# A change to a kernel

A Trainium2 kernel in raw Bass. Each change is traced through the code before it is run; then its result is given, and at the end why.

## The inputs

From the reference program:

~~~python
kernel_name = 'mk_decoder_postln_d2_seqx_r8_b80cb1'
~~~

The reference program's inputs, by name, type and shape:

~~~text
x: float32 [8, 128, 256]
ctx_2048: float32 [8, 128, 256]
L0_attn_qkv_w: float32 [768, 256]
L0_attn_qkv_b: float32 [768]
L0_attn_gate_w: float32 [256, 256]
L0_attn_gate_b: float32 [256]
L0_attn_proj_w: float32 [256, 256]
L0_attn_proj_b: float32 [256]
L0_attn_norm_w: float32 [256]
L0_xattn_ssm_kernel: float32 [16, 256]
L0_xattn_D: float32 [16]
L0_ffn_gate_weight: float32 [8, 256]
L0_ffn_gate_up_weights: float32 [8, 352, 256]
L0_ffn_down_weights: float32 [8, 256, 176]
L0_ffn_shared_gate_up: float32 [704, 256]
L0_ffn_shared_down: float32 [256, 352]
L1_attn_Wq: float32 [256, 2048]
L1_attn_bq: float32 [2048]
L1_attn_Wk: float32 [256, 128]
L1_attn_bk: float32 [128]
L1_attn_Wv: float32 [256, 128]
L1_attn_bv: float32 [128]
L1_attn_Wo: float32 [2048, 256]
L1_attn_bo: float32 [256]
L1_xattn_Wq: float32 [256, 256]
L1_xattn_Wk: float32 [256, 256]
L1_xattn_Wv: float32 [256, 256]
L1_ffn_Wr: float32 [256, 1]
L1_ffn_br: float32 [1]
L1_ffn_W1: float32 [256, 1024]
L1_ffn_b1: float32 [1024]
L1_ffn_W2: float32 [1024, 256]
L1_ffn_b2: float32 [256]
~~~

## The kernel

This version passes the check below. Parts that the changes do not touch are left out, as marked.

~~~python
from contextlib import ExitStack
import numpy as np
import concourse.bass as bass
from concourse import mybir
ALU = mybir.AluOpType
ACT = mybir.ActivationFunctionType
AX = mybir.AxisListType
F32 = mybir.dt.float32
BF16 = mybir.dt.bfloat16
U32 = mybir.dt.uint32
I32 = mybir.dt.int32
P = 128
B, T, C = 8, 128, 256
KC = C // P
PAIRS = B // 2
LN_EPS = 1e-5
RMS_EPS = 1e-6
QMAX = 127.0
TINY = 1e-5
ROUND = 12582912.0
H0, D0 = 16, 16
HS, DS = 16, 8
NE, FE = 8, 176
FSH = 352
NF = NE * FE + FSH
NFT = -(-NF // P)
H1, D1 = 16, 128
H2, D2 = 32, 8
DFF = 1024
NFF = DFF // P
TOPK = 16
PAD = 32
CONSTS = {"ident": 128, "ones": 128, "before": 128, "iota": 128, "causal": 128, "cos": 128,
          "sin": 128, "minus_half": 64, "rms_eps": 64, "ln_eps": 1, "minus_one": 1,
          "euler": 8, "first_slot": 8}
CONST_AT = {}
# ... lines 37 to 40 left out
NCONST = _at
def build(nc, a):
    ctx = ExitStack()
    with ctx:
        def sb(name, shape, dt=F32):
            return ctx.enter_context(nc.sbuf_tensor(name, shape, dt))
        def sem(name):
            return ctx.enter_context(nc.semaphore(name))
        def rows(name, n):
            return a[name].rearrange("(o n) -> o n", o=1).broadcast_to([P, n])
        PS = ctx.enter_context(nc.psum_tensor("PS", [P, 8, 512], F32))
        def bank(p, k):
            return PS[:, 4 * p + k, :]
        X = sb("X", [P, B, C])
# ... lines 55 to 64 left out
        CT = sb("CT", [P, 2, KC, P])
# ... lines 66 to 73 left out
        Y = big[:, :].rearrange("p (l b n) -> p l b n", l=2, b=B)
        off = [0]
        def late(n):
            off[0] += n
            return big[:, off[0] - n:off[0]]
# ... lines 79 to 93 left out
        R = sb("R", [P, 2, C])
        XT = sb("XT", [P, 2, KC, P])
        WK = [sb(f"WK{i}", [P, 2, 2048]) for i in range(4)]
# ... lines 97 to 120 left out
        def cst(name, n=None):
            lo, hi = CONST_AT[name]
            return const[:, lo:hi if n is None else lo + n]
# ... lines 124 to 146 left out
        S = {f"{stage}_{n}": sem(f"{stage}_{n}") for stage, text in names.items() for n in text.split()}
        def nth(j, p, per=1, k=1, before=0):
            return j * (2 * per) + (p * per + k + before)
        def staggered(eng, turn):
            turn((0, 0), None)
            turn((0, 1), (0, 0))
            with eng.Fori(1, PAIRS) as j:
                turn((j, 0), (j - 1, 1))
                turn((j, 1), (j, 0))
            turn(None, (PAIRS - 1, 1))
        def staggered3(eng, turn):
            turn((0, 0), None, None)
            turn((0, 1), (0, 0), None)
            with eng.Fori(1, PAIRS) as j:
                turn((j, 0), (j - 1, 1), (j - 1, 0))
                turn((j, 1), (j, 0), (j - 1, 1))
            turn(None, (PAIRS - 1, 1), (PAIRS - 1, 0))
            turn(None, None, (PAIRS - 1, 1))
        w = WK[0][:, :, :].rearrange("p a b -> p (a b)")
        F = {"diag": w[:, 0:1024].rearrange("p (b n) -> p b n", b=B),
# ... lines 167 to 180 left out
        HEADS_A_TURN = HS // PAIRS
        toep = WK[3][:, :, 1280:1536]
        def conv_kv_tile(c, l):
            return WK[0][:, c % 2, 1024 + l * 512:1536 + l * 512]
        def head(j, c, before=0):
            return j * HEADS_A_TURN + (c + 1 + before)
        def conv_products(eng, j, c, l):
            h = ctxT[:, :, l, :].rearrange("p b (h i) -> p b h i", i=DS)[:, :, j * HEADS_A_TURN + c, :]
            out = conv_kv_tile(c, l).rearrange("p (b i k) -> p b i k", b=B, i=DS)
            return eng.tensor_tensor(out, h.unsqueeze(3).broadcast_to([P, B, DS, DS]),
                                     h.unsqueeze(2).broadcast_to([P, B, DS, DS]), ALU.mult)
        def qk_products(eng, p, half):
            qkv = WK[0][:, p, 0:3 * C].rearrange("p (n h d) -> p n h d", n=3, h=H0)
            hs = slice(half * H0 // 2, (half + 1) * H0 // 2)
            return eng.tensor_tensor(WK[1 + half][:, p, :].rearrange("p (h g d) -> p h g d", h=H0 // 2, g=H0),
                                     qkv[:, 0, hs, :].unsqueeze(2).broadcast_to([P, H0 // 2, H0, D0]),
                                     qkv[:, 1, :, :].unsqueeze(1).broadcast_to([P, H0 // 2, H0, D0]), ALU.mult)
        def pv_products(eng, p, half):
            e = probs(p).rearrange("p (h g) -> p h g", h=H0)
            v = WK[0][:, p, 2 * C:3 * C].rearrange("p (g d) -> p d g", g=H0)
            hs = slice(half * H0 // 2, (half + 1) * H0 // 2)
            return eng.tensor_tensor(WK[1 + half][:, p, :].rearrange("p (h d g) -> p h d g", h=H0 // 2, d=D0),
                                     e[:, hs, :].unsqueeze(2).broadcast_to([P, H0 // 2, D0, H0]),
                                     v.unsqueeze(1).broadcast_to([P, H0 // 2, D0, H0]), ALU.mult)
        def att_q(p):
            return WK[3][:, p, 768:768 + C // 2].bitcast(BF16)
        def probs(p):
            return WK[3][:, p, 0:H0 * H0]
        def PT3(p, i):
            return WK[2][:, p, i * 512:(i + 1) * 512]
        late2 = gu_w[:, :, :].rearrange("p k n -> p (k n)")
        def ET(p, i):
            return late2[:, (4 * p + i) * 512:(4 * p + i + 1) * 512]
        def OT(p):
            return late2[:, 4096 + p * 1024:4096 + (p + 1) * 1024]
        def VP(p):
            return WK[3][:, p, 0:H2 * PAD].rearrange("p (h d) -> p h d", d=PAD)
# ... lines 218 to 224 left out
                             (qkv_b, rows("qkv_b", 3 * C)), (proj_b, rows("proj_b", C)),
                             (norm_w, rows("norm_w", C))):
                sp.dma_start(dst, src).then_inc(w0_in, 16)
            for p in range(2):
                sp.sem_inc(x_free[p], 1)
            for s in range(5):
                if s == 1:
                    for dst, src in ((gu_w[:, :, :], a["gu_w"]), (w2, a["w2"])):
                        sp.dma_start(dst, src).then_inc(w2_in, 16)
                    sp.wait_ge(S["A_deq"], B)
                    sp.wait_ge(conv_kv, HS)
                    sp.dma_start(down_w, a["down_w"]).then_inc(w2_in, 16)
                if s == 2:
                    sp.wait_ge(S["B_g"], 2 * B)
                    for dst, src in ((wq, a["wq"]), (wkv, a["wkv"]), (wo, a["wo"]), (bq, rows("bq", H1 * D1)),
                                     (bkv, rows("bkv", 2 * D1)), (bo, rows("bo", C))):
                        sp.dma_start(dst, src).then_inc(w3_in, 16)
                    for dst, src in ((xwq, a["xwq"]), (xwkv, a["xwkv"])):
                        sp.dma_start(dst, src).then_inc(w4_in, 16)
                    for dst, src in ((wr, rows("wr", C)), (br, rows("br", 1)), (b1, a["b1"]),
                                     (w1, a["w1"]), (b2, rows("b2", C))):
                        sp.dma_start(dst, src).then_inc(w5_in, 16)
                with sp.Fori(PAIRS * s + 1, PAIRS * (s + 1) + 1) as n:
                    for p in range(2):
                        b = n * 2 + (p - 2 * PAIRS * s - 2)
                        if s:
                            sp.wait_ge(normed, n * 2 + (p - 2 * PAIRS * s - 2 + 1 + B * (s - 1) + 2))
                            src = X[:, b, :]
                        else:
                            src = a["x"][b, :, :]
                        sp.wait_ge(x_free[p], n)
                        sp.dma_start(Xc[:, p, :], src).then_inc(x_in[p], 16)
                        if s == 0:
                            for c in (2 * p, 2 * p + 1):
                                h = n * HEADS_A_TURN + (c - HEADS_A_TURN)
                                sp.wait_ge(conv_mm, n * HEADS_A_TURN + (c + 1 - HEADS_A_TURN))
                                sp.dma_start(toep[:, c % 2, :], a["toep"][h, :, :]).then_inc(toep_in[c % 2], 16)
                        if s == 4:
                            sp.wait_ge(S["E_qkv"], n * 2 + (p - 2 * PAIRS * s - 2 + 1))
                            sp.dma_start(CT[:, p, :, :], a["ctxT"][:, b, :, :]).then_inc(ctx_in[p], 16)
            for b in range(B):
                sp.wait_ge(S["F_out"], b + 1)
                sp.dma_start(a["out"][b, :, :], X[:, b, :]).then_inc(S["F_rest"], 16)
            sp.wait_ge(S["F_rest"], 16 * B)
        @block.gpsimd
        def _(pool):
            def norm_tail(j, p, s):
                pool.wait_ge(stats, nth(j, p, before=B * s))
                pool.tensor_tensor(ve[:, p, :], mv[:, p, 1:2], cst("ln_eps"), ALU.add)
                pool.drain()
                pool.tensor_tensor(rstd[:, p, :], ve[:, p, :], cst("minus_half", 1), ALU.pow)
                pool.drain()
                pool.tensor_scalar(R[:, p, :], R[:, p, :], mv[:, p, 0:1], rstd[:, p, :], ALU.subtract, ALU.mult)
                pool.drain()
                pool.tensor_copy(X[:, j * 2 + p, :], R[:, p, :]).then_inc(normed, 1)
            pool.wait_ge(const_in, 48)
            def conv_heads(j, cs):
                for c in cs:
                    pool.wait_ge(conv_mm, head(j, c))
                    conv_products(pool, j, c, 0)
                    conv_products(pool, j, c, 1).then_inc(conv_kv, 1)
            def ln_factors(j, p, s):
                pool.wait_ge(stats, nth(j, p, before=B * s))
                pool.tensor_tensor(ve[:, p, :], mv[:, p, 1:2], cst("ln_eps"), ALU.add)
                pool.tensor_tensor(nmean[:, p, :], mv[:, p, 0:1], cst("minus_one"), ALU.mult)
                pool.drain()
                pool.tensor_tensor(rstd[:, p, :], ve[:, p, :], cst("minus_half", 1), ALU.pow)
                pool.drain()
                pool.tensor_tensor(shift[:, p, :], nmean[:, p, :], rstd[:, p, :], ALU.mult).then_inc(ln_scale, 1)
            def turn(new, old, older):
                if new:
                    j, p = new
                    conv_heads(j, (2 * p, 2 * p + 1))
                if old:
                    j, p = old
                    pool.wait_ge(S["A_exp"], nth(j, p))
                    pv_products(pool, p, 1).then_inc(S["A_pv_hi"], 1)
                if older:
                    ln_factors(*older, 0)
                if new:
                    j, p = new
                    pool.wait_ge(S["A_deq"], nth(j, p))
                    qk_products(pool, p, 1).then_inc(S["A_qk_hi"], 1)
                if old:
                    j, p = old
                    pool.wait_ge(S["A_ss"], nth(j, p))
                    pool.tensor_tensor(rms[:, p, 0:1], sm[:, p, 4:5], cst("minus_half", 1), ALU.pow).then_inc(S["A_rms"], 1)
            staggered3(pool, turn)
            def turn(new, old):
                if old:
                    ln_factors(*old, 1)
            staggered(pool, turn)
            pool.wait_ge(normed, 2 + 2 * B)
            def turn(new, old):
                if new:
                    p = new[1]
                    pool.wait_ge(S["C_dl"], nth(*new))
                    pool.tensor_tensor(ex[:, p, :], cst("euler"), dl[:, p, :], ALU.pow).then_inc(S["C_ex"], 1)
                if old:
                    norm_tail(*old, 2)
            staggered(pool, turn)
            def rotate_half(j, p):
                q = WK[0][:, p, :].rearrange("p (h t d) -> p h t d", h=H1, t=2)
                o = WK[1][:, p, :].rearrange("p (h t d) -> p h t d", h=H1, t=2)
                sin = cst("sin").rearrange("p (t d) -> p t d", t=2)
                for i in range(4):
                    pool.wait_ge(S["D_qb"], nth(j, p, 4, i + 1))
                    hs = slice(4 * i, 4 * i + 4)
                    for t in range(2):
                        last = pool.tensor_tensor(o[:, hs, t, :], q[:, hs, 1 - t, :],
                                                  sin[:, t:t + 1, :].broadcast_to([P, 4, D1 // 2]), ALU.mult)
                    last.then_inc(S["D_half"], 1)
            def divide(j, p):
                e = WK[1][:, p, :].rearrange("p (h k) -> p h k", h=H1)
                for i in range(4):
                    hs = slice(4 * i, 4 * i + 4)
                    pool.wait_ge(S["D_rsum"], nth(j, p, 4, i + 1))
                    pool.tensor_tensor(e[:, hs, :], e[:, hs, :], rec[:, p, hs].unsqueeze(2).broadcast_to([P, 4, T]), ALU.mult)\
                        .then_inc(S["D_pn"], 1)
            def turn(new, old):
                if old:
                    divide(*old)
                if new:
                    rotate_half(*new)
                if old:
                    norm_tail(*old, 3)
            staggered(pool, turn)
            with pool.Fori(0, PAIRS) as j:
                for p in range(2):
                    norm_tail(j, p, 4)
            pool.wait_ge(S["F_stats"], B)
            pool.tensor_scalar(F["ve"], F["mv"][:, :, 1], LN_EPS, None, ALU.add)
            pool.drain()
            pool.tensor_tensor(F["rstd"], F["ve"], cst("minus_half", B), ALU.pow).then_inc(S["F_rstd"], 1)
        @block.vector
        def _(dve):
            def ln_stats(j, p, s):
                dve.drain()
                dve.bn_stats(st[:, p, :], R[:, p, :])
                dve.drain()
                dve.bn_aggr(mv[:, p, :], st[:, p, :]).then_inc(stats, 1)
            def r_free(j, p, s):
                dve.wait_ge(normed, nth(j, p, before=B * s))
            def quantise(j, p, src, dst, scale, wcol):
                dve.tensor_reduce(sm[:, p, scale:scale + 1], src, AX.X, ALU.max, apply_absolute_value=True)
                dve.drain()
                dve.tensor_scalar(sm[:, p, scale:scale + 1], sm[:, p, scale:scale + 1], TINY, None, ALU.max)
                dve.drain()
                dve.reciprocal(sm[:, p, 3:4], sm[:, p, scale:scale + 1])
                dve.tensor_scalar(sm[:, p, scale + 1:scale + 2], sm[:, p, scale:scale + 1], wsc[:, wcol:wcol + 1],
                                  1.0 / QMAX, ALU.mult, ALU.mult)
                dve.drain()
                dve.tensor_scalar(XN_q[:, p, :], src, sm[:, p, 3:4], QMAX, ALU.mult, ALU.mult)
                dve.drain()
                return dve.tensor_scalar(dst, XN_q[:, p, :], ROUND, -ROUND, ALU.add, ALU.add)
            XN_q = WK[3][:, :, 1024:1280]
            dve.wait_ge(const_in, 48)
            dve.tensor_copy(ident_bf[:, :], ident)
            dve.tensor_copy(causal_bf[:, :], cst("causal")).then_inc(bf_made, 1)
            dve.wait_ge(w0_in, 80)
            dve.tensor_reduce(wsc[:, 0:1], qkv_w, AX.XY, ALU.add, apply_absolute_value=True)
            dve.tensor_reduce(wsc[:, 1:2], proj_w, AX.XY, ALU.add, apply_absolute_value=True).then_inc(w_abs, 1)
            dve.wait_ge(w_abs_sum, 1)
            dve.tensor_scalar(wsc[:, 2:3], bank(1, 3)[:, 0:1], 1.0 / (3 * C * C), TINY, ALU.mult, ALU.max)
            dve.tensor_scalar(wsc[:, 3:4], bank(1, 3)[:, 1:2], 1.0 / (C * C), TINY, ALU.mult, ALU.max)
            dve.drain()
            def conv_taps(j, cs):
                for c in cs:
                    dve.wait_ge(toep_in[c % 2], j * 32 + (16 * (c // 2) + 16))
                    dve.scalar_tensor_tensor(toep[:, c % 2, 0:P], ident, d_skip[:, bass.ds(j * HEADS_A_TURN + c, 1)],
                                             toep[:, c % 2, 0:P], ALU.mult, ALU.add).then_inc(conv_w, 1)
            def quantise_x(j, p):
                dve.wait_ge(x_in[p], j * 16 + 16)
                quantise(j, p, Xc[:, p, :], xq[:, p, :], 0, 2).then_inc(S["A_xq"], 1)
            def dequantise(j, p):
                dve.wait_ge(S["A_qkv"], nth(j, p))
                dve.scalar_tensor_tensor(WK[0][:, p, 0:2 * C], bank(p, 1), sm[:, p, 1:2], qkv_b[:, 0:2 * C],
                                         ALU.mult, ALU.add)
                dve.scalar_tensor_tensor(WK[0][:, p, 2 * C:3 * C], bank(p, 2)[:, 0:C], sm[:, p, 1:2],
                                         qkv_b[:, 2 * C:3 * C], ALU.mult, ALU.add).then_inc(S["A_deq"], 1)
                dve.drain()
            def qk_sums(j, p):
                qk_products(dve, p, 0)
                dve.drain()
                dve.tensor_reduce(probs(p)[:, 0:P], WK[1][:, p, :].rearrange("p (n d) -> p n d", d=D0), AX.X, ALU.add)
            def less_max(j, p):
                dve.wait_ge(S["A_qk"], nth(j, p))
                e = probs(p).rearrange("p (h g) -> p h g", h=H0)
                score = (e[:, 0:H0 // 2, :], bank(p, 2)[:, C:C + P].rearrange("p (h g) -> p h g", g=H0))
                for half in (1, 0):
                    dve.tensor_reduce(mx[:, p, half * H0 // 2:(half + 1) * H0 // 2], score[half], AX.X, ALU.max)
                dve.drain()
                for half in range(2):
                    hs = slice(half * H0 // 2, (half + 1) * H0 // 2)
                    last = dve.tensor_tensor(e[:, hs, :], score[half], mx[:, p, hs].unsqueeze(2).broadcast_to([P, H0 // 2, H0]),
                                             ALU.subtract)
                last.then_inc(S["A_sub"], 1)
            def start_residual(j, p, bias):
                r_free(j, p, 0)
                dve.tensor_tensor(R[:, p, :], Xc[:, p, :], bias, ALU.add).then_inc(x_free[p], 1)
            def weighted_v(j, p):
                dve.wait_ge(S["A_exp"], nth(j, p))
                pv_products(dve, p, 0).then_inc(S["A_pv_lo"], 1)
                dve.tensor_reduce(nmx[:, p, :], probs(p).rearrange("p (h g) -> p h g", h=H0), AX.X, ALU.add)
                dve.drain()
                dve.reciprocal(rec[:, p, 0:H0], nmx[:, p, :])
                dve.drain()
            def attended(j, p):
                att = WK[3][:, p, 512:512 + C]
                dve.wait_ge(S["A_att"], nth(j, p))
                dve.tensor_tensor(att.rearrange("p (h d) -> p h d", d=D0),
                                  bank(p, 1)[:, 0:C].rearrange("p (h d) -> p h d", d=D0),
                                  rec[:, p, 0:H0].unsqueeze(2).broadcast_to([P, H0, D0]), ALU.mult)
                dve.drain()
                dve.tensor_tensor_reduce(XN_q[:, p, :], att, att, 1.0 / C, RMS_EPS, ALU.mult, ALU.add, sm[:, p, 4:5])\
                    .then_inc(S["A_ss"], 1)
            def quantise_att(j, p):
                att = WK[3][:, p, 512:512 + C]
                dve.wait_ge(S["A_rms"], nth(j, p))
                dve.scalar_tensor_tensor(att, att, rms[:, p, 0:1], norm_w, ALU.mult, ALU.mult)
                dve.drain()
                quantise(j, p, att, att_q(p), 5, 3).then_inc(S["A_xq2"], 1)
            def residual(j, p):
                dve.wait_ge(S["A_y"], nth(j, p))
                dve.scalar_tensor_tensor(R[:, p, :], bank(p, 2)[:, 0:C], sm[:, p, 6:7], R[:, p, :], ALU.mult, ALU.add)
                ln_stats(j, p, 0)
            def turn(new, old, older):
                if new:
                    quantise_x(*new)
                if older:
                    residual(*older)
                if old:
                    less_max(*old)
                if new:
                    conv_taps(new[0], (2 * new[1], 2 * new[1] + 1))
                if old:
                    weighted_v(*old)
                if new:
                    dequantise(*new)
                    qk_sums(*new)
                    start_residual(*new, proj_b)
                if old:
                    attended(*old)
                    quantise_att(*old)
            staggered3(dve, turn)
            dve.wait_ge(conv_out, 2 + 2 * HS)
            def gate(j, p):
                dve.wait_ge(S["B_xT"], nth(j, p))
                for l in range(2):
                    dve.tensor_tensor(WK[0][:, p, l * 1024:(l + 1) * 1024].rearrange("p (i h j) -> p h i j", i=DS, j=DS),
                                      Y[:, l, j * 2 + p, :].rearrange("p (h i j) -> p h i j", i=DS, j=DS),
                                      bank(p, 0)[:, l * P:(l + 1) * P].rearrange("p (h i) -> p h i", i=DS)
                                      .unsqueeze(3).broadcast_to([P, HS, DS, DS]), ALU.mult)\
                        .then_inc(S["B_g"], 1)
                r_free(j, p, 1)
                dve.tensor_copy(R[:, p, :], Xc[:, p, :]).then_inc(x_free[p], 1)
                dve.drain()
            def residual(j, p):
                dve.wait_ge(S["B_o"], nth(j, p))
                dve.tensor_tensor(R[:, p, :], bank(p, 1)[:, 0:C], R[:, p, :], ALU.add)
                ln_stats(j, p, 1)
            def turn(new, old):
                if new:
                    gate(*new)
                if old:
                    residual(*old)
            staggered(dve, turn)
            NU = NE + 1
            def unit(p, e):
                n = NE + 2 * FE if e == 0 else 2 * FE
                return bank(p, e % 4)[:, n - 2 * FE:n]
            def route(j, p):
                dve.wait_ge(S["C_gu"], nth(j, p, NU, 1))
                dve.tensor_copy(lg[:, p, :], bank(p, 0)[:, 0:NE])
                dve.drain()
                dve.max(top[:, p, :], lg[:, p, :])
                dve.drain()
                dve.tensor_scalar(dl[:, p, :], lg[:, p, :], top[:, p, 0:1], None, ALU.subtract).then_inc(S["C_dl"], 1)
                dve.max_index(topi[:, p, :], top[:, p, :], lg[:, p, :])
                dve.drain()
                dve.tensor_copy(topf[:, p, :], topi[:, p, :])
                dve.drain()
                dve.tensor_scalar(chosen[:, p, :], cst("iota", NE), topf[:, p, 0:1], None, ALU.is_equal)
                dve.drain()
                dve.scalar_tensor_tensor(chosen[:, p, :], cst("iota", NE), topf[:, p, 1:2], chosen[:, p, :],
                                         ALU.is_equal, ALU.add)
                r_free(j, p, 2)
                dve.tensor_copy(R[:, p, :], Xc[:, p, :]).then_inc(x_free[p], 1)
                dve.wait_ge(S["C_ex"], nth(j, p))
                dve.reduce_sum(sm[:, p, 0:1], ex[:, p, :], axis=AX.X)
                dve.drain()
                dve.reciprocal(sm[:, p, 1:2], sm[:, p, 0:1])
                dve.drain()
                dve.scalar_tensor_tensor(cw[:, p, :], ex[:, p, :], sm[:, p, 1:2], chosen[:, p, :], ALU.mult, ALU.mult)
                dve.drain()
            def activate(j, p):
                for e in range(NU):
                    dve.wait_ge(S["C_silu"], nth(j, p, NU, e + 1))
                    if e < NE:
                        i = dve.scalar_tensor_tensor(WK[1][:, p, e * FE:(e + 1) * FE], WK[0][:, p, e * FE:(e + 1) * FE],
                                                     cw[:, p, e:e + 1], unit(p, e)[:, FE:2 * FE], ALU.mult, ALU.mult)
                    else:
                        i = dve.tensor_tensor(WK[1][:, p, NE * FE:NF], WK[0][:, p, NE * FE:NF],
                                              bank(p, 1)[:, 0:FSH], ALU.mult)
                    i.then_inc(S["C_act"], 1)
            def residual(j, p):
                dve.wait_ge(S["C_y"], nth(j, p))
                dve.tensor_tensor(R[:, p, :], bank(p, 0)[:, 0:C], R[:, p, :], ALU.add)
                ln_stats(j, p, 2)
            def turn(new, old):
                if new:
                    route(*new)
                if old:
                    residual(*old)
                if new:
                    activate(*new)
# ... lines 541 to 570 left out
            def row_max(j, p):
                for i in range(4):
                    hs = slice(4 * i, 4 * i + 4)
                    dve.wait_ge(S["D_s"], nth(j, p, 4, i + 1))
                    dve.tensor_reduce(mx[:, p, hs], bank(p, (i + 1) % 4).rearrange("p (g t) -> p g t", g=4), AX.X, ALU.max)
                    dve.drain()
                    dve.tensor_scalar(nmx[:, p, hs], mx[:, p, hs], -(D1 ** -0.5), None, ALU.mult).then_inc(S["D_max"], 1)
            def one_over_sum(j, p):
                for i in range(4):
                    hs = slice(4 * i, 4 * i + 4)
                    dve.wait_ge(S["D_exp"], nth(j, p, 4, i + 1))
                    dve.reciprocal(rec[:, p, hs], msq[:, p, hs]).then_inc(S["D_rsum"], 1)
            def copy_pT(j, p):
                for i in range(2, 4):
                    dve.wait_ge(S["D_pT"], nth(j, p, 4, i + 1))
                    dve.tensor_copy(PT3(p, i), bank(p, (i + 1) % 4)).then_inc(S["D_pT_sv"], 1)
            def copy_o(j, p):
                for i in range(2, 4):
                    dve.wait_ge(S["D_o"], nth(j, p, 4, i + 1))
                    dve.tensor_copy(WK[0][:, p, i * 512:(i + 1) * 512], bank(p, (i + 1) % 4)).then_inc(S["D_o_sv"], 1)
            def residual(j, p):
                dve.wait_ge(S["D_y"], nth(j, p))
                dve.tensor_tensor(R[:, p, :], bank(p, 1)[:, 0:C], R[:, p, :], ALU.add)
                ln_stats(j, p, 3)
            def turn(new, old):
                if old:
                    row_max(*old)
                    one_over_sum(*old)
                if new:
                    bias(*new)
                if old:
                    copy_pT(*old)
                if new:
                    rotate(*new, (0, 1))
                if old:
                    copy_o(*old)
                if new:
                    rotate(*new, (2, 3))
                if old:
                    residual(*old)
# ... lines 611 to 642 left out
            def residual(j, p):
                dve.wait_ge(S["E_o"], nth(j, p))
                o = PS[:, 4 * p + 2:4 * p + 4, :].rearrange("p k (h d) -> p (k h) d", d=PAD)
                dve.reciprocal(rec[:, p, 0:H2], o[:, :, D2])
                dve.drain()
                att = WK[3][:, p, H2 * PAD:H2 * PAD + C]
                dve.tensor_tensor(att.rearrange("p (h d) -> p h d", d=D2), o[:, :, 0:D2],
                                  rec[:, p, 0:H2].unsqueeze(2).broadcast_to([P, H2, D2]), ALU.mult)
                dve.drain()
                dve.tensor_tensor(R[:, p, :], R[:, p, :], att, ALU.add)
                ln_stats(j, p, 4)
            def turn(new, old):
                if new:
                    normalise_qk(*new)
                if old:
                    residual(*old)
# ... lines 659 to 670 left out
            dve.wait_ge(S["F_row"], 1)
            dve.tensor_reduce(F["max"], row, AX.X, ALU.max)
            for b in range(B):
                dve.tensor_scalar(F["tmp"][:, b, :], row[:, b, :], F["logit"][:, b:b + 1], 0.0, ALU.is_gt, ALU.add,
                                  accum_out=F["above"][:, b:b + 1])
            dve.drain()
            for b in range(B):
                dve.scalar_tensor_tensor(F["tmp"][:, b, :], row[:, b, :], F["logit"][:, b:b + 1], cst("before"),
                                         ALU.is_equal, ALU.mult, accum_out=F["tied"][:, b:b + 1])
            dve.drain()
            dve.tensor_tensor(F["rank"], F["above"], F["tied"], ALU.add)
            dve.tensor_tensor(F["e"], F["logit"], F["max"], ALU.subtract).then_inc(S["F_rank"], 1)
            dve.drain()
            dve.tensor_scalar(F["keep"], F["rank"], float(TOPK), None, ALU.is_lt)
            dve.tensor_scalar(F["far"], F["rank"], float(TOPK), 1000.0, ALU.is_ge, ALU.mult)
            dve.tensor_tensor(F["slot"], F["rank"], cst("first_slot"), ALU.add)
            dve.drain()
            dve.tensor_tensor(F["slot"], F["slot"], F["far"], ALU.add)
            dve.drain()
            for b in range(B):
                last = dve.tensor_scalar(F["pick"][:, b, :], cst("iota"), F["slot"][:, b:b + 1], None, ALU.is_equal)
            last.then_inc(S["F_pick"], 1)
            dve.wait_ge(S["F_ew"], 1)
            dve.tensor_tensor(F["e"], F["e"], F["keep"], ALU.mult).then_inc(S["F_keep"], 1)
            dve.wait_ge(S["F_esum"], 1)
            dve.reciprocal(F["esum"], PS[:, 7, 0:B])
            dve.drain()
            dve.tensor_tensor(F["w"], F["e"], F["esum"], ALU.mult)
            dve.tensor_scalar(F["R"], X[:, :, :], 2.0, None, ALU.mult)
            dve.wait_ge(S["F_pickT"], 1)
            dve.tensor_copy(F["pickT"].rearrange("p b n -> p (b n)"), PS[:, 4:6, :].rearrange("p k n -> p (k n)"))\
                .then_inc(S["F_pickT_sb"], 1)
            dve.wait_ge(S["F_down"], 1)
            dve.tensor_tensor(F["ol"], PS[:, 6, 0:C], b2, ALU.add).then_inc(S["F_ol"], 1)
            for b in range(B):
                dve.wait_ge(S["F_back"], b + 1)
                dve.scalar_tensor_tensor(F["R"][:, b, :], PS[:, b % 4, 0:C], F["w"][:, b:b + 1],
                                         F["R"][:, b, :], ALU.mult, ALU.add)
                dve.drain()
                dve.bn_stats(F["st"][:, b, :], F["R"][:, b, :])
                dve.drain()
                dve.bn_aggr(F["mv"][:, b, :], F["st"][:, b, :]).then_inc(S["F_stats"], 1)
            dve.wait_ge(S["F_rstd"], 1)
            for b in range(B):
                dve.tensor_scalar(X[:, b, :], F["R"][:, b, :], F["mv"][:, b, 0:1], F["rstd"][:, b:b + 1],
                                  ALU.subtract, ALU.mult).then_inc(S["F_out"], 1)
        @block.scalar
        def _(act):
            def copy(dst, src):
                return act.activation(dst, src, ACT.Copy)
            act.sem_inc(conv_out, 2)
            act.sem_inc(normed, 2)
            def normalise(j, p, s):
                act.wait_ge(ln_scale, nth(j, p, before=B * s))
                act.activation(X[:, j * 2 + p, :], R[:, p, :], ACT.Identity, bias=shift[:, p, :], scale=rstd[:, p, :])\
                    .then_inc(normed, 1)
            def conv_copies(j, cs):
                for c in cs:
                    for l in range(2):
                        act.wait_ge(conv_half if l == 0 else conv_mm, head(j, c, before=2 * l))
                        copy(Y[:, l, :, :].rearrange("p b (h n) -> p b h n", h=HS)[:, :, j * HEADS_A_TURN + c, :],
                             bank(l, 3).rearrange("p (b n) -> p b n", b=B)).then_inc(conv_out, 1)
            act.wait_ge(w0_in, 80)
            act.activation(qkv_sign, qkv_w, ACT.Sign)
            act.activation(proj_sign, proj_w, ACT.Sign).then_inc(w_signed, 1)
            def copy_xqT(j, p, made, copied):
                act.wait_ge(made, nth(j, p))
                copy(xqT[:, p, :, :].rearrange("p k t -> p (k t)"),
                     bank(p, 0 if made is S["A_xqT"] else 1)[:, 0:P].bitcast(BF16)).then_inc(copied, 1)
            def turn(new, old, older):
                if new:
                    copy_xqT(*new, S["A_xqT"], S["A_xqT_sb"])
                if old:
                    j, p = old
                    act.wait_ge(S["A_sub"], nth(j, p))
                    act.activation(probs(p), probs(p), ACT.Exp, scale=D0 ** -0.5).then_inc(S["A_exp"], 1)
                if new:
                    j, p = new
                    conv_copies(j, (2 * p, 2 * p + 1))
                if older:
                    normalise(*older, 0)
                if old:
                    copy_xqT(*old, S["A_xq2T"], S["A_xq2T_sb"])
            staggered3(act, turn)
            def turn(new, old):
                if old:
                    normalise(*old, 1)
            staggered(act, turn)
            def xt_copy(j, p, stage):
                act.wait_ge(S[f"{stage}_xT"], nth(j, p))
                copy(XT[:, p, :, :].rearrange("p k t -> p (k t)"), bank(p, 0)[:, 0:C]).then_inc(S[f"{stage}_xT_sb"], 1)
            NU = NE + 1
            def silu(j, p, units):
                for e in units:
                    act.wait_ge(S["C_gu"], nth(j, p, NU, e + 1))
                    n = FE if e < NE else FSH
                    at = NE if e == 0 else 0
                    act.activation(WK[0][:, p, e * FE:e * FE + n], bank(p, e % 4)[:, at:at + n], ACT.Silu).then_inc(S["C_silu"], 1)
            def copy_aT(j, p):
                for i in range(4):
                    act.wait_ge(S["C_aT"], nth(j, p, 4, i + 1))
                    if i < 3:
                        last = copy(WK[2][:, p, i * 512:(i + 1) * 512], bank(p, i))
                    else:
                        copy(WK[2][:, p, 1536:1664], bank(p, 3)[:, 0:P])
                        last = copy(WK[2][0:NF - 13 * P, p, 1664:1792], bank(p, 3)[0:NF - 13 * P, P:2 * P])
                last.then_inc(S["C_aT_sb"], 1)
            def turn(new, old):
                if new:
                    xt_copy(*new, "C")
                if old:
                    copy_aT(*old)
                if new:
                    act.wait_ge(S["C_dl"], nth(*new))
                    silu(*new, range(NU))
            staggered(act, turn)
            def copy_kT(j, p):
                act.wait_ge(S["D_qkT"], nth(j, p, 5, 1))
                copy(WK[3][:, p, 512:512 + P], bank(p, 0)[:, 0:P]).then_inc(S["D_qkT_sb"], 1)
            def copy_qT(j, p):
                for i in range(4):
                    act.wait_ge(S["D_qkT"], nth(j, p, 5, i + 2))
                    copy(WK[2][:, p, i * 512:(i + 1) * 512], bank(p, (i + 1) % 4)).then_inc(S["D_qkT_sb"], 1)
            def exponentials(j, p):
                for i in range(4):
                    act.wait_ge(S["D_max"], nth(j, p, 4, i + 1))
                    for n in range(4):
                        h = 4 * i + n
                        last = act.activation(WK[1][:, p, h * T:(h + 1) * T], bank(p, (i + 1) % 4)[:, n * T:(n + 1) * T],
                                              ACT.Exp, bias=nmx[:, p, h:h + 1], scale=D1 ** -0.5,
                                              accum_out=msq[:, p, h:h + 1])
                    last.then_inc(S["D_exp"], 1)
            def copy_pT(j, p):
                for i in range(2):
                    act.wait_ge(S["D_pT"], nth(j, p, 4, i + 1))
                    copy(PT3(p, i), bank(p, i + 1)).then_inc(S["D_pT_sa"], 1)
            def copy_o(j, p):
                for i in range(2):
                    act.wait_ge(S["D_o"], nth(j, p, 4, i + 1))
                    copy(WK[0][:, p, i * 512:(i + 1) * 512], bank(p, i + 1)).then_inc(S["D_o_sa"], 1)
            def turn(new, old):
                if new:
                    xt_copy(*new, "D")
                if old:
                    exponentials(*old)
                if old:
                    copy_pT(*old)
                if new:
                    copy_kT(*new)
                if old:
                    copy_o(*old)
                if new:
                    copy_qT(*new)
            staggered(act, turn)
            act.wait_ge(pads_clear, 1)
            def squares(j, p):
                act.wait_ge(S["E_qkv"], nth(j, p, before=2))
                act.activation(WK[2][:, p, 0:512], bank(p, 1), ACT.Square, scale=D2 ** -0.5)
                copy(VP(p)[:, :, 0:D2],
                     bank(p, 2)[:, 0:C].rearrange("p (h d) -> p h d", d=D2)).then_inc(S["E_sq"], 1)
            def copy_qkT(j, p):
                for i in range(4):
                    act.wait_ge(S["E_qkT"], nth(j, p, 4, i + 1))
                    last = copy(ET(p, i), bank(p, i))
                last.then_inc(S["E_qkT_sb"], 1)
            def exponentials(j, p, rd):
                for n in range(4 * rd, 4 * rd + 4):
                    act.wait_ge(S["E_s"], nth(j, p, 8, n + 1))
                    act.activation(WK[1 + n // 4][:, p, (n % 4) * 512:(n % 4 + 1) * 512], bank(p, n % 4), ACT.Exp,
                                   scale=D2 ** -0.5).then_inc(S["E_exp"], 1)
            def copy_oT(j, p):
                for i in range(2):
                    act.wait_ge(S["E_oT"], nth(j, p, 2, i + 1))
                    copy(OT(p)[:, i * 512:(i + 1) * 512], bank(p, i)).then_inc(S["E_oT_sb"], 1)
            def turn(new, old):
                if new:
                    xt_copy(*new, "E")
                if old:
                    exponentials(*old, 0)
                if new:
                    squares(*new)
                if old:
                    exponentials(*old, 1)
                if new:
                    copy_qkT(*new)
                if old:
                    copy_oT(*old)
# ... lines 858 to 862 left out
                last = copy(F["gath"][:, k, :], PS[:, 2 + k, 0:P])
            last.then_inc(S["F_gath_sb"], 1)
            act.wait_ge(w5_in, 80)
            for f in range(NFF):
                act.wait_ge(S["F_up"], f + 1)
                act.activation(F["hid"][:, f, :], PS[:, f % 4, 0:P], ACT.Gelu,
                               bias=b1[:, f:f + 1]).then_inc(S["F_gelu"], 1)
        @block.tensor
        def _(pe):
            def turn_x(j, p, s, stage):
                pe.wait_ge(x_in[p], j * 16 + (s * 64 + 16))
                for k in range(KC):
                    last = pe.transpose(bank(p, 0)[:, k * P:(k + 1) * P], Xc[:, p, k * P:(k + 1) * P], ident)
                last.then_inc(S[f"{stage}_xT"], 1)
            pe.sem_inc(conv_mm, 2)
            pe.sem_inc(S["E_qkv"], 2)
            pe.wait_ge(const_in, 48)
            pe.wait_ge(bf_made, 1)
            pe.wait_ge(w_abs, 1)
            pe.matmul(bank(1, 3)[:, 0:2], ones, wsc[:, 0:2], start=True, stop=True).then_inc(w_abs_sum, 1)
            def conv_heads(j, cs):
                for c in cs:
                    near, far = toep[:, c % 2, 0:P], toep[:, c % 2, P:2 * P]
                    pe.wait_ge(conv_w, head(j, c))
                    pe.wait_ge(conv_kv, head(j, c))
                    pe.wait_ge(conv_out, j * (2 * HEADS_A_TURN) + (2 * c + 1))
                    pe.matmul(bank(0, 3), near, conv_kv_tile(c, 0), start=True, stop=True).then_inc(conv_half, 1)
                    pe.wait_ge(conv_out, j * (2 * HEADS_A_TURN) + (2 * c + 2))
                    pe.matmul(bank(1, 3), near, conv_kv_tile(c, 1), start=True, stop=False)
                    pe.matmul(bank(1, 3), far, conv_kv_tile(c, 0), start=False, stop=True).then_inc(conv_mm, 1)
            pe.wait_ge(w_signed, 1)
            def transpose_xq(j, p, xq_p, k0, made, done):
                pe.wait_ge(made, nth(j, p))
                for k in range(KC):
                    last = pe.transpose(bank(p, k0)[:, 0:P].bitcast(BF16)[:, k * P:(k + 1) * P], xq_p[:, k * P:(k + 1) * P], ident_bf[:, :])
                last.then_inc(done, 1)
            def qkv(j, p):
                pe.wait_ge(S["A_xqT_sb"], nth(j, p))
                for n, (lo, hi) in enumerate(((0, 512), (512, 768))):
                    for k in range(KC):
                        last = pe.matmul(bank(p, 1 + n)[:, 0:hi - lo], xqT[:, p, k, :], qkv_sign[:, k, lo:hi],
                                         start=(k == 0), stop=(k == KC - 1))
                last.then_inc(S["A_qkv"], 1)
            def pv_sums(j, p):
                for half, made in enumerate((S["A_pv_lo"], S["A_pv_hi"])):
                    pe.wait_ge(made, nth(j, p))
                    for g in range(H0):
                        last = pe.matmul(bank(p, 1)[:, half * P:(half + 1) * P], ident,
                                         WK[1 + half][:, p, :].rearrange("p (n g) -> p g n", g=H0)[:, g, :],
                                         start=(g == 0), stop=(g == H0 - 1))
                last.then_inc(S["A_att"], 1)
            def qk_sums(j, p):
                pe.wait_ge(S["A_qk_hi"], nth(j, p))
                for d in range(D0):
                    last = pe.matmul(bank(p, 2)[:, C:C + P], ident,
                                     WK[2][:, p, :].rearrange("p (n d) -> p d n", d=D0)[:, d, :],
                                     start=(d == 0), stop=(d == D0 - 1))
                last.then_inc(S["A_qk"], 1)
            def project(j, p):
                pe.wait_ge(S["A_xq2T_sb"], nth(j, p))
                for k in range(KC):
                    last = pe.matmul(bank(p, 2)[:, 0:C], xqT[:, p, k, :], proj_sign[:, k, :], start=(k == 0), stop=(k == KC - 1))
                last.then_inc(S["A_y"], 1)
            def turn(new, old, older):
                if new:
                    transpose_xq(*new, xq[:, new[1], :], 0, S["A_xq"], S["A_xqT"])
                if older:
                    pe.wait_ge(stats, nth(*older))
                if new:
                    qkv(*new)
                    conv_heads(new[0], (2 * new[1], 2 * new[1] + 1))
                if old:
                    pv_sums(*old)
                if new:
                    qk_sums(*new)
                if old:
                    transpose_xq(*old, att_q(old[1]), 1, S["A_xq2"], S["A_xq2T"])
                    project(*old)
            staggered3(pe, turn)
            def gated_sums(j, p):
                for l in range(2):
                    pe.wait_ge(S["B_g"], nth(j, p, 2, l + 1))
                    for i in range(DS):
                        c = l * 1024 + i * P
                        last = pe.matmul(bank(p, 1)[:, l * P:(l + 1) * P], WK[0][:, p, c:c + P], ident,
                                         start=(i == 0), stop=(i == DS - 1))
                last.then_inc(S["B_o"], 1)
            def turn(new, old):
                if new:
                    turn_x(*new, 1, "B")
                if old:
                    gated_sums(*old)
            staggered(pe, turn)
            NU = NE + 1
            pe.wait_ge(w2_in, 48)
            def gates(j, p, units):
                for e in units:
                    lo = NE + e * 2 * FE if e else 0
                    hi = NE + (e + 1) * 2 * FE
                    if e >= 4:
                        pe.wait_ge(S["C_act"], nth(j, p, NU, e - 3))
                    for k in range(KC):
                        last = pe.matmul(bank(p, e % 4)[:, 0:hi - lo], XT[:, p, k, :], gu_w[:, k, lo:hi],
                                         start=(k == 0), stop=(k == KC - 1))
                    last.then_inc(S["C_gu"], 1)
            def shared_gates(j, p):
                pe.wait_ge(S["C_act"], nth(j, p, NU, 6))
                for n in range(2):
                    c = NE + 2 * FE * NE + n * FSH
                    for k in range(KC):
                        last = pe.matmul(bank(p, n)[:, 0:FSH], XT[:, p, k, :], gu_w[:, k, c:c + FSH],
                                         start=(k == 0), stop=(k == KC - 1))
                last.then_inc(S["C_gu"], 1)
            def transpose_act(j, p):
                pe.wait_ge(S["C_act"], nth(j, p, NU, NU))
                for i in range(4):
                    for f in range(4 * i, min(4 * i + 4, NFT)):
                        w = min(P, NF - f * P)
                        last = pe.transpose(bank(p, i)[0:w, (f % 4) * P:(f % 4 + 1) * P], WK[1][:, p, f * P:f * P + w], ident)
                    last.then_inc(S["C_aT"], 1)
            def project_down(j, p):
                pe.wait_ge(S["C_aT_sb"], nth(j, p))
                for f in range(NFT):
                    w = min(P, NF - f * P)
                    last = pe.matmul(bank(p, 0)[:, 0:C], WK[2][0:w, p, f * P:(f + 1) * P], down_w[0:w, f, :],
                                     start=(f == 0), stop=(f == NFT - 1))
                last.then_inc(S["C_y"], 1)
            def turn(new, old):
                if new:
                    pe.wait_ge(stats, nth(new[0] - 1, new[1], before=2 * B))
                    turn_x(*new, 2, "C")
                if old:
                    transpose_act(*old)
                if new:
                    pe.wait_ge(S["C_xT_sb"], nth(*new))
                    gates(*new, (0,))
                if old:
                    project_down(*old)
                if new:
                    gates(*new, range(1, NE))
                    shared_gates(*new)
            staggered(pe, turn)
            pe.wait_ge(w3_in, 96)
            def keys_values(j, p):
                pe.wait_ge(S["D_xT_sb"], nth(j, p))
                for k in range(KC):
                    last = pe.matmul(bank(p, 0)[:, 0:2 * D1], XT[:, p, k, :], wkv[:, k, :], start=(k == 0), stop=(k == KC - 1))
                last.then_inc(S["D_kv"], 1)
            def queries(j, p):
# ... lines 1012 to 1019 left out
            def transpose_k(j, p):
                pe.wait_ge(S["D_qb"], nth(j, p, 4, 4))
                pe.transpose(bank(p, 0)[:, 0:P], WK[3][:, p, 0:D1], ident).then_inc(S["D_qkT"], 1)
# ... lines 1023 to 1041 left out
            def transpose_p(j, p):
                for i in range(4):
                    pe.wait_ge(S["D_pn"], nth(j, p, 4, i + 1))
                    for n in range(4):
                        c = (4 * i + n) * T
                        last = pe.transpose(bank(p, (i + 1) % 4)[:, n * T:(n + 1) * T], WK[1][:, p, c:c + T], ident)
                    last.then_inc(S["D_pT"], 1)
            def heads_out(j, p):
                for i in range(4):
                    pe.wait_ge(S["D_pT_sa" if i < 2 else "D_pT_sv"], nth(j, p, 2, i % 2 + 1))
                    pe.matmul(bank(p, (i + 1) % 4), WK[3][:, p, D1:2 * D1], PT3(p, i), start=True, stop=True).then_inc(S["D_o"], 1)
            def project(j, p):
                for i in range(4):
                    pe.wait_ge(S["D_o_sa" if i < 2 else "D_o_sv"], nth(j, p, 2, i % 2 + 1))
                    for h in range(4 * i, 4 * i + 4):
                        last = pe.matmul(bank(p, 1)[:, 0:C], WK[0][:, p, h * T:(h + 1) * T], wo[:, h, :],
                                         start=(h == 0), stop=(h == H1 - 1))
                last.then_inc(S["D_y"], 1)
            def turn(new, old):
                if new:
                    turn_x(*new, 3, "D")
                if old:
                    scores(*old)
                if new:
                    keys_values(*new)
                    queries(*new)
                if old:
                    transpose_p(*old)
                if new:
                    transpose_k(*new)
                if old:
                    heads_out(*old)
                if new:
                    transpose_q(*new, range(4))
                if old:
                    project(*old)
# ... lines 1078 to 1086 left out
            def queries(j, p):
                pe.wait_ge(S["E_xT_sb"], nth(j, p))
                for k in range(KC):
                    last = pe.matmul(bank(p, 1)[:, 0:C], XT[:, p, k, :], xwq[:, k, :], start=(k == 0), stop=(k == KC - 1))
                last.then_inc(S["E_qkv"], 1)
# ... lines 1092 to 1115 left out
            def transpose_o(j, p):
                for i in range(2):
                    pe.wait_ge(S["E_oT_sb"], nth(j, p, 2, i + 1))
                    for g in range(4):
                        last = pe.transpose(bank(p, 2 + i)[:, g * P:(g + 1) * P], OT(p)[:, (4 * i + g) * P:(4 * i + g + 1) * P], ident)
                last.then_inc(S["E_o"], 1)
            def turn(new, old):
                if new:
                    turn_x(*new, 4, "E")
                if old:
                    pe.wait_ge(S["E_qkT_sb"], nth(*old))
                    scores(*old, 0)
                if new:
                    keys_values(*new)
                    queries(*new)
                if old:
                    scores(*old, 1)
                    heads_out(*old, 0)
                if new:
                    transpose_qk(*new)
                if old:
                    heads_out(*old, 1)
                    transpose_o(*old)
# ... lines 1139 to 1173 left out
def constants():
    c = np.zeros((P, NCONST), np.float32)
    def put(name, value):
        c[:, CONST_AT[name][0]:CONST_AT[name][1]] = value
# ... lines 1178 to 1185 left out
    put("cos", np.tile(np.cos(ang), (1, 2)))
# ... lines 1187 to 1194 left out
def kernel(**inputs):
# ... lines 1196 to 1198 left out
    def tiles(w):
        n = -(-w.shape[0] // P)
        if n * P != w.shape[0]:
            w = np.concatenate([w, np.zeros((n * P - w.shape[0], w.shape[1]), w.dtype)])
        return w.reshape(n, P, -1).transpose(1, 0, 2)
# ... lines 1204 to 1234 left out
    a = {k[3:]: nc.dram_tensor(k, v.shape, F32, kind="ExternalInput").ap() for k, v in arrays.items()}
    a["out"] = nc.dram_tensor("out_0", (B, T, C), F32, kind="ExternalOutput").ap()
# ... lines 1237 to 1240 left out
~~~

## The check

Each version is built for the chip and then run in the instruction-level simulator with its race detector on. The run must end, and the outputs must be finite and agree with the reference within bounds. A version can fail by a data race, a semaphore race, a deadlock, NaN or inf, wrong values, a read of memory that it has not written, or a refusal by the build. The simulator fills memory that was never written with NaN and refuses most reads of bytes that still belong to an earlier tile. The race detector takes semaphore waits and drains, with what follows from them, as order. Queue order serves between TensorE's matmuls and transposes, except in the row-tile case below; on another engine it does not order a compute instruction's write after an earlier compute instruction's read, whatever the distance. It also counts as data races, when nothing orders them, two engines on one PSUM bank and 32-partition quadrant, reads included; two matmuls from different row tiles of one tiling mode into one bank and quadrant; and two Pool instructions in which different Q7 cores both read or both write the same 16 partitions, the cores being counted from each operand's start partition. A wait on an engine's compute instruction covers its earlier compute instructions. Most reads of SBUF or PSUM bytes last written under another tensor's name are refused, padding included.

## Change 1, to the kernel above

~~~diff
--- before.py
+++ after.py
@@ -292,9 +292,6 @@
                 pool.drain()
                 pool.tensor_tensor(shift[:, p, :], nmean[:, p, :], rstd[:, p, :], ALU.mult).then_inc(ln_scale, 1)
             def turn(new, old, older):
-                if new:
-                    j, p = new
-                    conv_heads(j, (2 * p, 2 * p + 1))
                 if old:
                     j, p = old
                     pool.wait_ge(S["A_exp"], nth(j, p))
@@ -303,12 +300,16 @@
                     ln_factors(*older, 0)
                 if new:
                     j, p = new
+                    conv_heads(j, (2 * p,))
                     pool.wait_ge(S["A_deq"], nth(j, p))
                     qk_products(pool, p, 1).then_inc(S["A_qk_hi"], 1)
                 if old:
                     j, p = old
                     pool.wait_ge(S["A_ss"], nth(j, p))
                     pool.tensor_tensor(rms[:, p, 0:1], sm[:, p, 4:5], cst("minus_half", 1), ALU.pow).then_inc(S["A_rms"], 1)
+                if new:
+                    j, p = new
+                    conv_heads(j, (2 * p + 1,))
             staggered3(pool, turn)
             def turn(new, old):
                 if old:
@@ -407,6 +408,7 @@
                 qk_products(dve, p, 0)
                 dve.drain()
                 dve.tensor_reduce(probs(p)[:, 0:P], WK[1][:, p, :].rearrange("p (n d) -> p n d", d=D0), AX.X, ALU.add)
+                dve.drain()
             def less_max(j, p):
                 dve.wait_ge(S["A_qk"], nth(j, p))
                 e = probs(p).rearrange("p (h g) -> p h g", h=H0)
@@ -449,12 +451,12 @@
                 dve.scalar_tensor_tensor(R[:, p, :], bank(p, 2)[:, 0:C], sm[:, p, 6:7], R[:, p, :], ALU.mult, ALU.add)
                 ln_stats(j, p, 0)
             def turn(new, old, older):
+                if old:
+                    less_max(*old)
                 if new:
                     quantise_x(*new)
                 if older:
                     residual(*older)
-                if old:
-                    less_max(*old)
                 if new:
                     conv_taps(new[0], (2 * new[1], 2 * new[1] + 1))
                 if old:
@@ -738,19 +740,20 @@
                 copy(xqT[:, p, :, :].rearrange("p k t -> p (k t)"),
                      bank(p, 0 if made is S["A_xqT"] else 1)[:, 0:P].bitcast(BF16)).then_inc(copied, 1)
             def turn(new, old, older):
-                if new:
-                    copy_xqT(*new, S["A_xqT"], S["A_xqT_sb"])
                 if old:
                     j, p = old
                     act.wait_ge(S["A_sub"], nth(j, p))
                     act.activation(probs(p), probs(p), ACT.Exp, scale=D0 ** -0.5).then_inc(S["A_exp"], 1)
                 if new:
-                    j, p = new
-                    conv_copies(j, (2 * p, 2 * p + 1))
+                    copy_xqT(*new, S["A_xqT"], S["A_xqT_sb"])
                 if older:
                     normalise(*older, 0)
+                if new:
+                    conv_copies(new[0], (2 * new[1],))
                 if old:
                     copy_xqT(*old, S["A_xq2T"], S["A_xq2T_sb"])
+                if new:
+                    conv_copies(new[0], (2 * new[1] + 1,))
             staggered3(act, turn)
             def turn(new, old):
                 if old:
@@ -930,14 +933,16 @@
                     pe.wait_ge(stats, nth(*older))
                 if new:
                     qkv(*new)
-                    conv_heads(new[0], (2 * new[1], 2 * new[1] + 1))
                 if old:
                     pv_sums(*old)
                 if new:
+                    conv_heads(new[0], (2 * new[1],))
                     qk_sums(*new)
                 if old:
                     transpose_xq(*old, att_q(old[1]), 1, S["A_xq2"], S["A_xq2T"])
                     project(*old)
+                if new:
+                    conv_heads(new[0], (2 * new[1] + 1,))
             staggered3(pe, turn)
             def gated_sums(j, p):
                 for l in range(2):
~~~

### Trace

**Step 1. Hunks.**
- Pool `turn`: the leading `conv_heads(j, (2 * p, 2 * p + 1))` is split. The even head goes before `wait_ge(S["A_deq"])`, the odd head to the end. Touches `WK[0][:, c%2, 1024:2048]`, `conv_mm`, `conv_kv`.
- DVE `qk_sums`: a trailing `dve.drain()`. Touches `probs(p)`.
- DVE `turn`: `less_max(old)` moves ahead of `quantise_x` and `residual`. Touches `mx`, `probs`, `bank(p,2)`, `A_qk`, `A_sub`.
- ACT `turn`: Exp goes first, then `copy_xqT(new)`, `normalise`, even `conv_copies`, `copy_xqT(old)`, odd `conv_copies`. Touches `xqT`, `Y`, banks 3, `conv_out`.
- PE `turn`: `pv_sums(old)` now precedes the even conv head; the odd head goes last. Touches banks 1 to 3, `conv_half`, `conv_mm`.

**Step 2. First turn, new=(0,0).** Do the split heads hang?
- Pool head 0 needs `conv_mm` >= 1 and `pe.sem_inc(conv_mm, 2)` supplies 2. Pool then raises `conv_kv` to 1 and waits A_deq 1.
- DVE: `quantise_x`, taps 0 and 1 (SP loads both, needing `conv_mm` >= 1 and >= 2), then `dequantise` after PE's `qkv`, which needs ACT's `copy_xqT`. None of this needs a conv product.
- PE head 0: `conv_w` 1, `conv_kv` 1, `conv_out` >= 1 and >= 2 (ACT gave 2). `conv_mm` becomes 3. `qk_sums` takes A_qk_hi 1 from Pool.
- Pool's head 1 needs `conv_mm` >= 2. PE head 1 needs `conv_kv` 2 and `conv_out` >= 3 and >= 4, which are ACT's two copies of head 0 (waiting `conv_half` 1, `conv_mm` 3).
The turn completes.

**Step 3. Second turn, new=(0,1), old=(0,0).**
- DVE starts with A_qk 1, already produced. A_sub frees ACT's Exp; A_exp frees Pool's `pv_products` and DVE's `weighted_v`.
- DVE taps 2 and 3 need `toep` loads gated by `conv_mm` >= 3 and >= 4, so heads 0 and 1. Both finish in PE's first turn, with no use of second-turn DVE work.
- PE transposes and runs `qkv` for (0,1), then `pv_sums(0,0)`, whose inputs DVE and Pool make before anything that waits on PE conv of this turn.
- Head 2: `conv_kv` 3 (Pool waits `conv_mm` >= 3), `conv_out` >= 5 and >= 6, the copies of head 1 at the end of ACT's first turn.
- Pool's A_rms comes after `qk_products(new)` and A_ss. DVE reaches `attended` after A_att, and `quantise_att` gives A_xq2.
- PE transposes att, ACT copies it before its odd conv copies, and PE projects. Only then does head 3 run, needing `conv_out` >= 7 and >= 8 from the even copies, which ACT made before `copy_xqT(old)`.
So ACT's new order does not sit on an odd head that itself awaits A_xq2T_sb.

**Step 4. Middle turn, new=(1,0), old=(0,1), older=(0,0).**
- DVE: `less_max(0,1)`, `quantise_x(1,0)`, `residual(0,0)` (A_y 1 from PE's second turn), which posts stats 1.
- Pool: `pv_products(0,1)`, `ln_factors(0,0)`, then head 4 with `conv_mm` >= 5 (heads 0 to 2 done).
- ACT: Exp, `copy_xqT`, `normalise` after ln_scale 1, so normed is 3.
- DVE's `r_free(1,0)` asks `normed` >= 3, later on its queue than the stats that start that chain.
- PE: `pe.wait_ge(stats, nth(0,0))` is met from DVE's early part.
No cycle.

**Step 5. Last turns.** With new=(3,1), head 15 waits `conv_mm` >= 16 on Pool, reached after head 13 (2+14). Drain turns: new None, old (3,1), older (3,0) runs no conv; DVE does `less_max`, `residual`, `weighted_v`, `attended`, `quantise_att`. The final one is only `residual`, `ln_factors`, `normalise` and a stats wait. Totals are `conv_kv` 16, `conv_mm` 18, `conv_out` 34, matching `conv_out, 2 + 2 * HS` and `conv_kv, HS`.

**Step 6. DVE read-after-write.** `less_max` now may follow `qk_sums` closely: after the first turn only `start_residual` lies between. It reads `score[0]` = `probs(p)[:, 0:128]`, written by `dve.tensor_reduce(probs(p)[:, 0:P], ...)`. The Trainium skill's VectorE page says a same-engine read after write needs more than queue order. The added `dve.drain()` stands after that reduce and before the read; closed. `mx` is drained inside `less_max`.

**Step 7. DVE write-after-read around the move.** After the previous turn's last drain only `tensor_scalar(dst, XN_q...)` is left, on the other p (`att_q`, 768:896). `less_max` writes `mx` and `probs` (0:256) of its own p: disjoint. After it, `quantise_x` touches `sm`, `XN_q`, `xq` of new p. In the drain turn `residual` follows directly and uses `R`, `sm[6]`, `mv`, of the other p. `weighted_v` overwrites `WK[1][:, p]`, which the drained `qk_sums` reduce read. No pair remains.

The upper half of `probs(p)`, written by `less_max`, was last read on Pool by `pv_products` for (j-1,p). DVE has since waited A_rms for that pair, posted later on Pool; ordered.

**Step 8. PSUM banks.**
- `less_max(old)` reads `bank(p_old,2)`. PE's next write there is `project(old)`, behind A_xq2_T_sb and so behind DVE's A_xq2. At the end of the prior turn `project` used the other p.
- `qkv(new)` overwrites banks 1 and 2 of older's p: `pe.wait_ge(stats, nth(*older))` still precedes it.
- `pv_sums(old)`, now earlier, writes `bank(p_old,1)`; DVE's `dequantise(old)` read it before A_deq, and A_deq leads to A_qk_hi, A_qk, A_sub, A_exp, A_pv.
- Banks (0,3) and (1,3): each matmul still waits its `conv_out` count before overwriting, and no other turn A work uses them after `w_abs_sum`, which DVE reads before `conv_w`.

Correction to the first bullet: the semaphore's name is `A_xq2T_sb`.

**Step 9. SBUF across engines.**
- `conv_kv_tile` slot c%2: Pool's wait h+1 means heads through h-2 finished, the previous user of the slot. Columns 1024:2048 miss qkv's 0:768.
- `WK[2][:, p_new]`: Pool's `qk_products` waits A_deq(new), after A_qkv(new), after PE's `pv_sums(older)`. `pv_products(old)` waits A_exp, after A_qk.
- `xqT[:, p_new]`: ACT's copy waits A_xqT(new), issued by PE after `project(older)`; that wait covers earlier PE instructions.
- `rms`: Pool writes after A_ss, which follows DVE's earlier read.

**Step 10. Later stages.** SP's `down_w` load still waits A_deq 8 and `conv_kv` 16. DVE's gate overwrites `WK[0]` only after `conv_out` 34, hence after every conv read. C's bank 3 use follows through B_g. The left-out overlay lines are unseen, but these gates did not change. Semaphores keep one incrementing engine each in the moved code. New operands are the old ones, and `(2 * p,)` is a valid tuple.

**Step 11. Forecast.** No fault was found. The riskiest new access is `less_max` reading `probs(p)[:, 0:P]` soon after the DVE reduce, closed by the `dve.drain()` added in `qk_sums`. The version is expected to pass.

Verdict before the run: it passes the check (chance of passing: 92 in 100).

### Result

The version passed the check.

## Why change 1 passed

A near version failed with a data race:

~~~text
RaceCondition: Single-core race (core 0)
READ(WK3) without proper synchronization with prior op WRITE(WK3) which is DVE instruction #18, but this READ is only synchronized with DVE instructions through #17.
Prior Instruction I-833 : DVE TensorReduce out=[dt.float32@WK3_set:[[4096, 128], [1, 128]]] in=[dt.float32@WK1_set:[[4096, 128], [16, 128], [1, 16]]] op=AluOpType.add axis=AxisListType.X 
Current Instruction I-838 : DVE TensorReduce out=[dt.float32@mx_set:[[32, 128], [1, 8]]] in=[dt.float32@WK3_set:[[4096, 128], [16, 8], [1, 16]]] op=AluOpType.max axis=AxisListType.X 
~~~

From that version to this one:

~~~diff
--- before.py
+++ after.py
@@ -409,4 +409,5 @@
                 dve.drain()
                 dve.tensor_reduce(probs(p)[:, 0:P], WK[1][:, p, :].rearrange("p (n d) -> p n d", d=D0), AX.X, ALU.add)
+                dve.drain()
             def less_max(j, p):
                 dve.wait_ge(S["A_qk"], nth(j, p))
~~~

The weakest place is the first turn's end. `less_max(*old)` now opens the next DVE turn, so only `start_residual` lies between it and `qk_sums`. In the kernel before the change, `quantise_x` ran first and its `dve.drain()` calls came between; the one turn without `new` that runs `less_max` had the drains of `quantise_att` and `residual`.

`qk_sums` ends by writing `probs(p)[:, 0:P]`, which lies in `WK[3]`. `less_max` reduces `score[0]`, the same columns, into `mx`. Its wait on `A_qk` does not cover that write: `A_qk` follows `A_qk_hi` and `A_deq`, and `A_deq` is posted before `qk_sums`.

The near version lacked only the drain at the end of `qk_sums`. Its message names exactly this pair: I-833 writes WK3 and I-838 reads it, synchronized only through DVE instruction #17 while the write is #18. That the pair is the first turn's is likely; the message prints no turn. The added `dve.drain()` supplies the order.

The rule comes from the check: waits and drains order DVE accesses, and program order alone does not serve a read after a write. The VectorE page agrees that program order is not enough, but says one intervening DVE op removed the staleness; here `start_residual` and the `score[1]` reduction intervene. The near version was not run on a chip.

The split conv heads hold because each conv wait asks only for earlier heads or for earlier steps of the same head, and no other wait that stands ahead of a head needs that head.

The trace in hindsight. The forecast was right. Step 6 decided it: it found the shortened distance from `qk_sums` to `less_max` and closed it with the added `dve.drain()`, the line whose absence failed the near version.

Step 7 is false in "After the previous turn's last drain only `tensor_scalar(dst, XN_q...)` is left": after turn (0,0) there is no `quantise_att`, so what is left is `start_residual`, which writes `R`. It is disjoint from `mx` and `probs`, so the close stands.

The semaphore counts recount correctly: `conv_kv` 16, `conv_mm` 18, `conv_out` 34. The pass settles for the simulator the doubts about deadlock and bank conflicts. Step 10 leaves the left-out overlay lines unseen, resting on unchanged gates.

To carry over. When a DVE block is moved ahead of another, check whether the drains inside the block it jumped over were what ordered its reads, and whether a drain or a wait covering the write now stands between them.
